# A change to a kernel

A Trainium2 kernel in raw Bass. Each change is traced through the code before it is run; then its result is given, and at the end why.

## The inputs

From the reference program:

~~~python
kernel_name = 'mk_decoder_postln_d2_seqx_r8_01f5c1'
~~~

The reference program's inputs, by name, type and shape:

~~~text
x: float32 [32, 128, 128]
ctx_1024: float32 [32, 128, 128]
L0_attn_Wq: float32 [24, 128]
L0_attn_Wk: float32 [24, 128]
L0_attn_Wv: float32 [128, 128]
L0_attn_Wo: float32 [128, 128]
L0_attn_scale: float32 []
L0_xattn_ln_gamma: float32 [128]
L0_xattn_ln_beta: float32 [128]
L0_xattn_w_q: float32 [128, 1024]
L0_xattn_w_kv: float32 [128, 2048]
L0_xattn_w_out: float32 [1024, 128]
L0_xattn_b_out: float32 [128]
L0_xattn_gate: float32 [1]
L0_ffn_router_w: float32 [128, 8]
L0_ffn_gate_proj: float32 [8, 128, 352]
L0_ffn_up_proj: float32 [8, 128, 352]
L0_ffn_down_proj: float32 [8, 352, 128]
L1_attn_W_in: float32 [400, 128]
L1_attn_conv_w: float32 [384, 4]
L1_attn_conv_b: float32 [384]
L1_attn_A_param: float32 [16]
L1_attn_dt_bias: float32 [16]
L1_attn_W_out: float32 [128, 128]
L1_xattn_Wq_c: float32 [128, 128]
L1_xattn_bq_c: float32 [128]
L1_xattn_Wk_s: float32 [128, 128]
L1_xattn_bk_s: float32 [128]
L1_xattn_Wv_s: float32 [128, 128]
L1_xattn_bv_s: float32 [128]
L1_xattn_Wq_s: float32 [128, 128]
L1_xattn_bq_s: float32 [128]
L1_xattn_Wk_c: float32 [128, 128]
L1_xattn_bk_c: float32 [128]
L1_xattn_Wv_c: float32 [128, 128]
L1_xattn_bv_c: float32 [128]
L1_xattn_Wg: float32 [128, 256]
L1_xattn_bg: float32 [128]
L1_ffn_Wr: float32 [128, 8]
L1_ffn_br: float32 [8]
L1_ffn_W1: float32 [8, 128, 512]
L1_ffn_b1: float32 [8, 512]
L1_ffn_W2: float32 [8, 512, 128]
L1_ffn_b2: float32 [8, 128]
~~~

## The kernel

This version passes the check below. Parts that the changes do not touch are left out, as marked.

~~~python
from contextlib import ExitStack
import numpy as np
import concourse.bass as bass
from concourse import mybir
F32 = mybir.dt.float32
F32R = mybir.dt.float32r
BF16 = mybir.dt.bfloat16
I32 = mybir.dt.int32
U32 = mybir.dt.uint32
ALU = mybir.AluOpType
ACT = mybir.ActivationFunctionType
AX = mybir.AxisListType
NB = 32
HB = 16
NT = 39
# ... lines 16 to 25 left out
C_E, C_DD, C_MQ, C_MK, C_N0 = 0, 256, 512, 513, 514
# ... lines 27 to 34 left out
C_N = C_J + 40
def constants():
# ... lines 37 to 60 left out
    c[:, C_MQ] = np.where((p % 32) // 6 == 1, -1.0, 0.0)
    c[:, C_MK] = np.where((p % 32) // 3 % 2 == 1, -1.0, 0.0)
    return c
class Prog:
# ... lines 65 to 68 left out
    def add(self, eng, fn, wait, inc, step=1):
        waits = []
        for t in wait:
            if t is not None and self.seen.get((eng, t[0]), 0) < t[1]:
                self.seen[(eng, t[0])] = t[1]
                waits.append(t)
        if inc is not None:
            inc = (inc.split(".")[0] if step == 1 else inc) + "." + eng
        if inc is not None and inc not in self.sems:
            self.sems[inc] = self.ctx.enter_context(self.nc.semaphore(inc.replace(".", "_")))
            self.count[inc] = 0
        self.q[eng].append((waits, fn, inc, step))
# ... lines 81 to 84 left out
    def play(self, eng, e):
        for waits, fn, inc, step in self.q[eng]:
            for n, v in waits:
                e.wait_ge(self.sems[n], v)
            ins = fn(e)
            if inc is not None:
                ins.then_inc(self.sems[inc], step)
def build(nc, a, out):
    with ExitStack() as ctx:
        P = Prog(nc, ctx)
        def mm(o, lhsT, rhs, start=True, stop=True, wait=(), inc=None):
            return P.add("pe", lambda e: e.matmul(o, lhsT, rhs, start=start, stop=stop,
                                                  skip_group_check=True), wait, inc)
        def tp(o, i, wait=(), inc=None):
            return P.add("pe", lambda e: e.transpose(o, i, ident), wait, inc)
        def tt(o, x, y, op, wait=(), inc=None, eng="dve"):
            return P.add(eng, lambda e: e.tensor_tensor(o, x, y, op), wait, inc)
        def ts(o, x, s1, s2, op0, op1=None, wait=(), inc=None, eng="dve"):
            if op1 is None:
                return P.add(eng, lambda e: e.tensor_scalar(o, x, s1, None, op0), wait, inc)
            return P.add(eng, lambda e: e.tensor_scalar(o, x, s1, s2, op0, op1), wait, inc)
        def stt(o, x, s, y, op0, op1, wait=(), inc=None):
            return P.add("dve", lambda e: e.scalar_tensor_tensor(out=o, in0=x, scalar=s, in1=y, op0=op0, op1=op1),
                         wait, inc)
        def red(o, x, op, wait=(), inc=None, neg=False):
            return P.add("dve", lambda e: e.tensor_reduce(o, x, AX.X, op, negate=neg), wait, inc)
        def scan(o, x, y, wait=(), inc=None):
            return P.add("dve", lambda e: e.tensor_tensor_scan(o, x, y, 0.0, ALU.mult, ALU.add), wait, inc)
        def cp(o, x, wait=(), inc=None, eng="dve"):
            if eng == "act":
                return P.add("act", lambda e: e.activation(o, x, ACT.Copy), wait, inc)
            return P.add(eng, lambda e: e.tensor_copy(o, x), wait, inc)
        def rcp(o, x, wait=(), inc=None):
            return P.add("dve", lambda e: e.reciprocal(o, x), wait, inc)
        def act(o, x, f, wait=(), inc=None, bias=0.0, scale=1.0, accum=None):
            if accum is None:
                return P.add("act", lambda e: e.activation(o, x, f, bias=bias, scale=scale), wait, inc)
            return P.add("act", lambda e: e.activation(o, x, f, bias=bias, scale=scale, accum_out=accum), wait, inc)
        def fill(o, v, wait=(), inc=None, eng="dve"):
            return P.add(eng, lambda e: e.memset(o, v), wait, inc)
        def dma(o, x, wait=(), inc=None, eng="sp"):
            return P.add(eng, lambda e: e.dma_start(o, x), wait, inc, 16)
# ... lines 127 to 140 left out
        XT = at("XT", NB * 128)[:, :]
        CT = at("CT", NB * 128)[:, :]
        KON = at("KON", C_N)[:, :]
        PAR = at("PAR", S_N + 64)[:, :]
        ident = KON[:, C_ID:C_ID + 128]
# ... lines 146 to 160 left out
        HI = [at(f"HI{i}", 512, F32R, off=r2 + 40960 + 2048 * i)[:, :] for i in range(2)]
        KS = [at(f"KS{i}", 512, F32R, off=r2 + 45056 + 2048 * i)[:, :] for i in range(2)]
# ... lines 163 to 169 left out
        WQA = at("WQA", 256, off=r4)[:, :].rearrange("p (t c) -> p t c", t=2)
        WKA = at("WKA", 256, off=r4 + 1024)[:, :].rearrange("p (t c) -> p t c", t=2)
        WVA = at("WVA", 256, off=r4 + 2048)[:, :]
        AHI = at("AHI", 2048, F32R, off=r4 + 8192)[:, :].rearrange("p (h c) -> p h c", h=16)
        WOA = at("WOA", 256, off=r4 + 3072)[:, :].rearrange("p (t c) -> p t c", t=2)
        QA = [at(f"QA{i}", 1024, F32R, off=r2 + 16384 + 4096 * i)[:, :].rearrange("p (t n) -> p t n", t=2) for i in range(2)]
        VA = [at(f"VA{i}", 256, off=r2 + 24576 + 1024 * i)[:, :] for i in range(4)]
        PP = [at(f"PP{i}", 512)[:, :].rearrange("p (j s) -> p j s", j=4) for i in range(4)]
        PP += [at(f"PP{i}", 512, off=r2 + 28672 + 2048 * (i - 4))[:, :].rearrange("p (j s) -> p j s", j=4) for i in (4, 5)]
        depth = {"A": 6, "B": 4, "E": 4}
# ... lines 180 to 195 left out
        bank = [t[:, :] for t in PS]
        rel = {}
        def last(key):
            return rel.get(key, [])
        WQR = at("WQR", 128, off=r3 + 12288)[:, :]
        t_kon0 = dma(KON[0:128, 0:C_N0], a["kon"][:, 0:C_N0], inc="ld.kon0", eng="act")
        t_par = dma(PAR[:, 0:S_N], a["par"], inc="ld.par")
        t_wqr = dma(WQR[0:24, :], a["wqr"], inc="ld.wqr")
        t_wk = dma(WKA, a["wk"], inc="ld.wk")
        t_kon1 = dma(KON[:, C_N0:C_N1], a["kon"][:, C_N0:C_N1], inc="ld.kon1", eng="act")
        t_wv = dma(WVA, a["wv"], inc="ld.wv", eng="act")
        t_xt, t_x = [], []
        for c in range(8):
            t_xt.append(dma(XT[:, 512 * c:512 * c + 512], a["xT"][:, 512 * c:512 * c + 512], inc=f"ld.xt{c}"))
# ... lines 210 to 212 left out
            t_x.append(dma(X[:, 4 * c:4 * c + 4, :], a["x"][:, 4 * c:4 * c + 4, :], inc=f"ld.x{c}"))
# ... lines 214 to 217 left out
        t_mf = stt(MF[0:24, :], KON[0:24, C_E:C_E + 256], PAR[0:24, S_SCALE:S_SCALE + 1],
                   KON[0:24, C_DD:C_DD + 256], ALU.mult, ALU.add, wait=[t_par, t_kon0], inc="A.mf")
        t = mm(bank[7][:, 0:256], WQR[0:24, :], MF[0:24, :], wait=[t_mf, t_wqr], inc="A.wq")
        t_wq = cp(WQA, bank[7][:, 0:256].rearrange("p (t c) -> p t c", t=2), wait=[t], inc="A.wqc")
        rel["Y"] = [t_wq]
        t_mfr = t
        cp(identb, ident, wait=[t_kon1], inc="k.bf")
        for j in range(4):
            t_bf = cp(maskb[:, 128 * j:128 * j + 128], KON[:, C_MASK:C_MASK + 128], inc="k.bf")
        t_sw = fill(SW[:, 0:1], -0.5, inc="k.sw", eng="pool")
        nln = [0]
        def ln_stats(z, wait):
            k = nln[0] % 12
            nln[0] += 1
            t = P.add("dve", lambda e: e.bn_stats(ST[k][:, 0:6], z), list(wait) + last(("ln", k)), "ln.st")
            t = P.add("dve", lambda e: e.bn_aggr(MV[k][:, 0:2], ST[k][:, 0:6]), [t], "ln.ag")
            t = ts(MV[k][:, 2:3], MV[k][:, 1:2], EPS, None, ALU.add, wait=[t], inc="ln.ep")
            t = tt(MV[k][:, 3:4], MV[k][:, 2:3], SW[:, 0:1], ALU.pow, wait=[t, t_sw], inc="ln.pw", eng="pool")
            return k, t
        def ln_apply(o, z, st, wait, inc):
            k, t = st
            t = ts(o, z, MV[k][:, 0:1], MV[k][:, 3:4], ALU.subtract, ALU.mult, wait=list(wait) + [t], inc=inc)
            rel[("ln", k)] = [t]
            return t
        def sm_max(ph, u, sb, t_s):
            k = u % depth[ph]
            return red(MX[:, k, :], sb, ALU.max, wait=[t_s] + last(("MX", k)), inc=ph + ".max", neg=True)
        def sm_exp(ph, u, sb, t_m):
            k = u % depth[ph]
            for j in range(4):
                t = act(PP[k][:, j, :], sb[:, j, :], ACT.Exp, bias=MX[:, k, j:j + 1],
                        accum=SM[:, k, j:j + 1],
                        wait=([t_m] + last(("PP", k)) + last(("SM", k))) if j == 0 else (),
                        inc=ph + ".exp")
            rel[("MX", k)] = [t]
            return t
        def sm_rec(ph, u, t_e):
            k = u % depth[ph]
            t = rcp(RS[:, k, :], SM[:, k, :], wait=[t_e] + last(("RS", k)), inc=ph + ".rec")
            rel[("SM", k)] = [t]
            return t
        def sm_nrm(ph, u, t_r):
            k = u % depth[ph]
            t = tt(PP[k], PP[k], RS[:, k, :].unsqueeze(2).broadcast_to((128, 4, 128)), ALU.mult,
                   wait=[t_r], inc=ph + ".nrm", eng="pool")
            rel[("RS", k)] = [t]
            return t
        def sm_tp(ph, u, tb, t_n, free):
            k = u % depth[ph]
            for j in range(4):
                t = tp(tb[:, 128 * j:128 * j + 128], PP[k][:, j, :], wait=([t_n] + free) if j == 0 else (),
# ... lines 269 to 295 stand in the diff
                if c == 0:
                    k = cp(KB[0][r, t, :, j, :], src, wait=[g, t_kb[0]], inc="A.kd")
                else:
                    k = dma(KB[c % 2][r, t, :, j, :].bitcast(F32), src.bitcast(F32),
                            wait=[g, t_kb[c % 2]] + last(("KB", c % 2)), inc=f"A.kd{c % 2}{t}")
            rel[("KS", t)] = [k]
# ... lines 302 to 311 stand in the diff
            b, t = u // 2, u % 2
            c = b // 4
            sb = bank[u % 2]
            mm(sb, identb, maskb, start=True, stop=False,
               wait=[t_bf, tA["q", c, t], tA["k", c, t]] + last(("S", u % 2)))
            g = mm(sb, QA[c % 2][:, t, 128 * (b % 4):128 * (b % 4) + 128], KB[c % 2][:, t, b % 4, :, :],
                   start=False, stop=True, inc="A.s")
            if u % 8 == 7:
                rel[("QA", c % 2)] = [g]
                rel[("KB", c % 2)] = [g]
            s3 = sb.rearrange("p (j s) -> p j s", j=4)
            g = sm_max("A", u, s3, g)
            g = sm_exp("A", u, s3, g)
            rel[("S", u % 2)] = [g]
            tA["e", u] = g
        def A_norm(u):
            tA["n", u] = sm_nrm("A", u, sm_rec("A", u, tA["e", u]))
        def A_T(u):
            tb = bank[(2, 6)[u % 2]]
            g = sm_tp("A", u, tb, tA["n", u], last(("T", u % 2)))
            g = cp(PT[u % 3], tb.rearrange("p (j s) -> p j s", j=4), wait=[g] + last(("PT", u % 3)), inc="A.pt",
                   eng="act")
            rel[("T", u % 2)] = [g]
            tA["pt", u] = g
        def A_AV(u):
            b, t = u // 2, u % 2
            for j in range(4):
                g = mm(bank[4][32 * j:32 * j + 32, 128 * t:128 * t + 128],
                       VA[b % 4][:, 128 * t + 32 * j:128 * t + 32 * j + 32], PT[u % 3][:, j, :],
                       wait=([tA["pt", u], tA["v", b]] + (last("O") if t == 0 else [])) if j == 0 else (),
                       inc="A.av" if j == 3 else None)
            rel[("PT", u % 3)] = [g]
            if t == 1:
                rel[("VA", b % 4)] = [g]
                g = cp(OT[b % 2][:, 0:256], bank[4][:, 0:256], wait=[g] + last(("OT", b % 2)), inc="A.ot", eng="dve")
                rel["O"] = [g]
                tA["ot", b] = g
        def A_out(b):
            for t in range(2):
                g = mm(bank[7][:, 0:128], OT[b % 2][:, 128 * t:128 * t + 128], WOA[:, t, :], start=(t == 0),
                       stop=(t == 1), wait=([tA["ot", b], t_wo] + last("Y")) if t == 0 else (),
                       inc="A.y" if t else None)
            rel[("OT", b % 2)] = [g]
            g = tt(X[:, b, :], bank[7][:, 0:128], X[:, b, :], ALU.add, wait=[g, t_x[b // 4]], inc="A.z")
            rel["Y"] = [g]
            tA["ln", b] = ln_stats(X[:, b, :], [g])
        def A_ln(b):
            g = ln_apply(X[:, b, :], X[:, b, :], tA["ln", b], [], "A.x1")
            tA["x1", b] = g
            tA["ln2", b] = ln_stats(X[:, b, :], [g])
        def A_ln2(b):
            g = ln_apply(XH[b % 4], X[:, b, :], tA["ln2", b], last(("XH", b % 4)), "A.xh")
            tA["xh", b] = g
            tA["xb", b] = tt(X[:, b, :], X[:, b, :], BT, ALU.add, wait=[g, t_bt], inc="A.xb", eng="pool")
        def A_xn(b):
            m = 7
            g = tp(bank[m][:, 0:128], XH[b % 4], wait=[tA["xh", b]] + last("Y"), inc="A.xt")
            rel[("XH", b % 4)] = [g]
            tA["xt_pe"] = g
            g = ts(XT[:, 128 * b:128 * b + 128], bank[m][:, 0:128], PAR[:, S_GAMMA:S_GAMMA + 1],
                   PAR[:, S_BETA:S_BETA + 1], ALU.mult, ALU.add, wait=[g] + last(("XT", b)), inc="A.xn")
# ... lines 373 to 382 stand in the diff
            m = m_bank()
            for j in range(4):
                h = 4 * k + j
                g = mm(bank[m][:, 128 * j:128 * j + 128], WQT[:, h, :], WKT[:, h, :],
                       wait=([t_wqt, t_wkt] + last(("M", m))) if j == 0 else (), inc="B.ah" if j == 3 else None)
            rel["WQT"] = [g]
            x = bank[m].rearrange("p (h c) -> p h c", h=4)
            g = act(AHI[:, 4 * k:4 * k + 4, :], x, ACT.Copy, scale=0.125, wait=[g], inc="B.ahc")
            g = stt(AL[:, 4 * k:4 * k + 4, :], x, 0.125, AHI[:, 4 * k:4 * k + 4, :].bitcast(F32), ALU.mult, ALU.subtract, wait=[g],
                    inc="B.ahc")
            rel[("M", m)] = [g]
            tA["ah", k] = g
        tB = {}
        def parts(o, x, wait):
            g = cp(o[0], x, wait=wait, inc="B.hi", eng="act")
            return tt(o[1], x, o[0].bitcast(F32), ALU.subtract, wait=[g], inc="B.lo", eng="pool")
        def mm3(o, lhsT, rhs, wait, inc):
            mm(o, lhsT[0], rhs[0], start=True, stop=False, wait=wait)
            mm(o, lhsT[0], rhs[1], start=False, stop=False)
            return mm(o, lhsT[1], rhs[0], start=False, stop=True, inc=inc)
        def B_parts(c):
            k, n = c % 2, slice(256 * c, 256 * c + 256)
            tB["xr", c] = parts((XR[k][:, 0, :], XR[k][:, 1, :]), XT[:, n],
                                [tA["xn", 2 * c], tA["xn", 2 * c + 1]] + last(("XR", k)))
            tB["cr", c] = parts((CR[k][:, 0, :], CR[k][:, 1, :]), CT[:, n], [t_ct] + last(("CR", k)))
        def B_q(c, k):
            m = m_bank()
            for j in range(2):
                h = 2 * k + j
                g = mm3(bank[m][:, 256 * j:256 * j + 256], (AHI[:, h, :], AL[:, h, :]),
                        (XR[c % 2][:, 0, :], XR[c % 2][:, 1, :]),
                        ([tA["ah", h // 4], tB["xr", c]] + last(("M", m))) if j == 0 else (), "B.q" if j else None)
            rel[("XR", c % 2)] = [g]
            g = cp(QB[c % 2][:, 2 * k:2 * k + 2, :], bank[m].rearrange("p (h t) -> p h t", h=2),
                   wait=[g] + last(("QB", c % 2)) + last("WQT"), inc="B.qc", eng="act" if k % 2 else "dve")
            rel[("M", m)] = [g]
            tB["q", c, k] = g
        def B_v(c, k):
            m = m_bank()
            b, n = slice(128 * (k // 2), 128 * (k // 2) + 128), slice(512 * (k % 2), 512 * (k % 2) + 512)
            g = mm3(bank[m], (CR[c % 2][:, 0, b], CR[c % 2][:, 1, b]), (WVH[:, n], WVL[:, n]),
                    [tB["cr", c], tB["wv"]] + last(("M", m)), "B.v")
            rel[("CR", c % 2)] = [g]
            g = cp(VB[c % 2][:, k // 2, n], bank[m],
                   wait=[g] + last(("VB", c % 2)), inc="B.vc", eng="act" if k % 2 else "dve")
            rel[("M", m)] = [g]
            tB["v", c, k] = g
        def jobs(c):
            q = [lambda k=k: B_q(c, k) for k in range(8)]
            v = [lambda k=k: B_v(c, k) for k in range(4)]
            return q[0:2] + v[0:1] + q[2:4] + v[1:2] + q[4:6] + v[2:3] + q[6:8] + v[3:4]
# ... lines 434 to 440 stand in the diff
                j = i - lag
                if j >= 0 and j % 2 == 0 and j // 2 < NB:
                    fn(j // 2)
        NA = NU + 6
        for i in range(NA):
            if i < NU:
                A_S(i)
            if i < NU:
                if i % 2 == 0:
                    A_v(i // 2)
            if i == 9:
                t_wqt = dma(WQT, a["wqT"], inc="ld.wqt")
                t_wkt = dma(WKT, a["wkT"], inc="ld.wkt")
                t_ct = dma(CT, a["cT"], inc="ld.ct")
# ... lines 455 to 462 stand in the diff
                A_T(i - 4)
            if 6 <= i < NU + 6:
                A_AV(i - 6)
            A_tail(i)
# ... lines 467 to 472 stand in the diff
            if 1 <= i <= NU:
                A_norm(i - 1)
# ... lines 475 to 482 stand in the diff
                first_jobs.pop(0)()
        a_pe = last(("VA", (NB - 1) % 4)) + last(("KB", 1))
# ... lines 485 to 492 stand in the diff
        t_bf2 = cp(oneb, KON[:, C_ONE:C_ONE + 128], inc="k.bf", eng="act")
        def B_S(u):
            c, bb, hq = u // 8, (u // 4) % 2, u % 4
            b = 2 * c + bb
            sb = bank[u % 2]
            for j in range(4):
                h = 4 * hq + j
                g = mm(sb[:, 128 * j:128 * j + 128], QB[c % 2][:, h, 128 * bb:128 * bb + 128],
                       CT[:, 128 * b:128 * b + 128],
                       wait=([t_ct, tB["q", c, 2 * hq], tB["q", c, 2 * hq + 1]] + last(("S", u % 2)))
                       if j == 0 else (), inc="B.s" if j == 3 else None)
            if u % 8 == 7:
                rel[("QB", c % 2)] = [g]
            s3 = sb.rearrange("p (j s) -> p j s", j=4)
            g = sm_max("B", u, s3, g)
            g = sm_exp("B", u, s3, g)
            rel[("S", u % 2)] = [g]
            tB["e", u] = g
        def B_norm(u):
            tB["n", u] = sm_nrm("B", u, sm_rec("B", u, tB["e", u]))
        def B_T(u):
            tb = bank[2 + u % 2]
            g = sm_tp("B", u, tb, tB["n", u], last(("T", u % 2)))
            g = cp(PT[u % 3], tb.rearrange("p (j s) -> p j s", j=4), wait=[g] + last(("PT", u % 3)), inc="B.pt",
                   eng="dve")
            rel[("T", u % 2)] = [g]
            tB["pt", u] = g
        def B_AV(u):
            c, bb, hq = u // 8, (u // 4) % 2, u % 4
            b = 2 * c + bb
            for j in range(4):
                h = 4 * hq + j
                g = mm(bank[4][64 * (j % 2):64 * (j % 2) + 64, 128 * (j // 2):128 * (j // 2) + 128],
                       VB[c % 2][:, bb, 64 * h:64 * h + 64], PT[u % 3][:, j, :],
                       wait=([tB["pt", u], tB["v", c, 2 * bb + hq // 2]] + last("O")) if j == 0 else (),
                       inc="B.av" if j == 3 else None)
            rel[("PT", u % 3)] = [g]
            tB["av_pe"] = g
            if u % 8 == 7:
                rel[("VB", c % 2)] = [g]
            g = cp(OT[b % 2][:, 256 * hq:256 * hq + 256], bank[4][:, 0:256],
                   wait=[g] + (last(("OT", b % 2)) if hq == 0 else []), inc="B.ot", eng="dve")
            rel["O"] = [g]
            tB["ot", b] = g
        def B_out(b):
            for k in range(8):
                g = mm(bank[7][:, 0:128], OT[b % 2][:, 128 * k:128 * k + 128], WOB[:, k, :], start=(k == 0),
                       stop=(k == 7), wait=([tB["ot", b], t_wob] + last("Y")) if k == 0 else (),
# ... lines 541 to 543 left out
            g = tt(X[:, b, :], bank[7][:, 0:128], X[:, b, :], ALU.add, wait=[g, tA["xb", b]], inc="B.z")
# ... lines 545 to 548 left out
        def B_tp(b):
            m = m_bank()
            g = tp(bank[m][:, 0:128], X[:, b, :], wait=[tB["x2", b]] + last(("M", m)), inc="B.xt")
            g = cp(XH[b % 4], bank[m][:, 0:128], wait=[g] + last(("XH", b % 4)), inc="B.xtc", eng="act")
# ... lines 553 to 555 left out
        def B_route(b):
            m = m_bank()
# ... lines 558 to 560 left out
            g = cp(SC[:, b, :], bank[m][:, 0:8], wait=[g], inc="B.rc")
# ... lines 562 to 575 left out
        xs = [nc.dram_tensor(f"xs{h}", [NT * 128, 128], F32, kind="Internal").ap() for h in range(2)]
        ys = [nc.dram_tensor(f"ys{h}", [NT * 128, 128], F32, kind="Internal").ap() for h in range(2)]
        t_z = fill(BTZ, 0.0, inc="k.z", eng="pool")
        t_xz = [dma(xs[h].rearrange("(t p) c -> p t c", p=128), BTZ.unsqueeze(1).broadcast_to((128, NT, 128)),
                    wait=[t_z], inc=f"C.xz{h}", eng="act") for h in range(2)]
        tC = {}
        def route(h):
# ... lines 583 to 587 left out
            e8 = KON[:, C_E8:C_E8 + 8].unsqueeze(1).broadcast_to((128, HB, 8))
# ... lines 589 to 591 left out
            g = red(m1, s, ALU.max, wait=[tB["r", HB * h + HB - 1], tA["xn", NB - 1]] + last("route"), inc=n)
# ... lines 593 to 599 left out
            for oh, m, v in ((oh1, mp, mv), (oh2, m2, mv2)):
                src = p if oh is oh1 else t1
                if oh is oh2:
                    g = stt(RW[3], RW[1], -2.0, RW[0], ALU.mult, ALU.add, wait=[g], inc=n)
# ... lines 604 to 608 left out
                g = tt(t2, t2, e8, ALU.mult, wait=[g], inc=n)
# ... lines 610 to 615 left out
            m = m_bank()
# ... lines 617 to 621 left out
            g = cp(excl, bank[m][:, 0:128], wait=[g, k], inc=n)
            g = cp(eb(cnt), bank[m][:, 128:256].rearrange("p (b e) -> p e b", e=8), wait=[g], inc=n)
# ... lines 624 to 628 left out
            g = tt(WR[h][:, 0, :], mp, RV[:, 6, :], ALU.mult, wait=[g], inc=n)
            g = tt(WR[h][:, 1, :], m2, RV[:, 6, :], ALU.mult, wait=[g], inc=n)
            yield
            g = scan(incl, KON[:, C_RST:C_RST + 128], cnt, wait=[g], inc=n)
# ... lines 633 to 639 left out
            g = cp(nt, NTI, wait=[g], inc=n)
            yield
            g = scan(tend, KON[:, C_ONE:C_ONE + 8], nt, wait=[g], inc=n)
            g = tt(tst, tend, nt, ALU.subtract, wait=[g], inc=n)
            yield
            g = ts(tst, tst, 128.0, None, ALU.mult, wait=[g], inc=n)
# ... lines 646 to 649 left out
            for k, oh in enumerate((oh1, oh2)):
                g = tt(t1, oh, v3(excl), ALU.mult, wait=[g], inc=n)
                yield
                g = red(RV[:, 10, :], t1, ALU.add, wait=[g], inc=n)
                g = cp(POS[h][:, k, :], RV[:, 10, :], wait=[g], inc=n)
                yield
            tC["pos", h] = g
            te = RTE[0:1, 0:NT * 8].rearrange("p (j e) -> p j e", e=8)
            g = tt(te, KON[0:1, C_J:C_J + NT].unsqueeze(2).broadcast_to((1, NT, 8)),
                   tend[0:1, :].unsqueeze(1).broadcast_to((1, NT, 8)), ALU.is_ge, wait=[g], inc=n)
            yield
            g = red(RTE[0:1, 320:320 + NT], te, ALU.add, wait=[g], inc=n)
            yield
            g = ts(TE[h][0:1, 0:NT], RTE[0:1, 320:320 + NT], 7.0, None, ALU.min, wait=[g], inc=n)
            tC["te", h] = g
            rel["route"] = [g]
            yield
        def scatter(h):
            for b in range(HB * h, HB * h + HB):
                for k in range(2):
                    idx = POS[h][:, k, b - HB * h:b - HB * h + 1]
                    tC["sc", h] = P.add("pool", lambda e, idx=idx, b=b: e.indirect_dma_start(
                        xs[h], bass.IndirectOffsetOnAxis(ap=idx, axis=0), X[:, b, :], None),
                        [tC["pos", h], tB["x2", b], t_xz[h]], f"C.sc{h}", 16)
                    yield
        def steps(gens):
            for g in gens:
                yield from g()
        WS = [at(f"WS{k}", WE, off=o_pt if k == 3 else r3 + 4608 * k)[:, :] for k in range(4)]
        HS = [at(f"HS{k}", 384, off=o_ot + 1536 * k)[:, :] for k in range(2)]
        AC = [at(f"AC{k}", 384, off=o_ot + 3072 + 1536 * k)[:, :] for k in range(2)]
        HS0 = [at(f"HSB{k}", 384, off=r0 + 1536 * k)[:, :] for k in range(2)]
        AC0 = [at(f"ACB{k}", 384, off=r0 + 3072 + 1536 * k)[:, :] for k in range(2)]
        def q_end():
            return [r for k in range(2) for n in ("XR", "CR") for r in last((n, k))]
        regs = {}
        def staged(o, w, width, idx, wait, inc):
            def fn(e):
                if "r" not in regs:
                    regs["r"] = e.alloc_register("expert")
                e.reg_load(regs["r"], idx)
                v = e.snap(regs["r"], min_val=0, max_val=7)
                return e.tensor_copy(o, w[:, bass.ds(v * width, width)])
            return P.add("dve", fn, wait, inc)
        def C_load(t):
            h, j, k = t // NT, t % NT, t % 4
            tC["xs", t] = dma(XS[k], xs[h][128 * j:128 * j + 128, :],
                                 wait=[tC["sc", h]] + q_end() + last(("XS", k)), inc=f"C.xs{k}")
        def C_T(t):
            bk = 1 + t % 2
            g = tp(bank[bk][:, 384:512], XS[t % 4], wait=[tC["xs", t]] + last(("GU", bk)), inc="C.t")
            rel[("XS", t % 4)] = [g]
            g = cp(XST[t % 2], bank[bk][:, 384:512], wait=[g] + last(("XST", t % 2)), inc="C.tc", eng="act")
            rel[("GU", bk)] = [g]
            tC["xt", t] = g
        def C_W(t):
            h, j = t // NT, t % NT
# ... lines 707 to 713 stand in the diff
                bk = 1 + 2 * u + t % 2
                for f in range(3):
                    g = mm(bank[bk][:, 128 * f:128 * f + 128], WS[t % 4][:, 384 * u + 128 * f:384 * u + 128 * f + 128],
                           XST[t % 2], wait=([tC["xt", t], tC["ws", t]] + last(("GU", bk))) if f == 0 else (),
                           inc="C.gu" if f == 2 else None)
                if u == 0:
                    if t < TS:
                        s = act(hs, bank[bk][:, 0:384], ACT.Silu, wait=[g] + last(("HS", t % 2)), inc="C.si")
                    else:
                        s = act(hs, bank[bk][:, 0:384], ACT.Tanh, scale=0.5, wait=[g] + last(("HS", t % 2)), inc="C.si")
                        s = stt(hs, hs, 1.0, bank[bk][:, 0:384], ALU.add, ALU.mult, wait=[s], inc="C.si")
                    rel[("GU", bk)] = [s]
            rel[("XST", t % 2)] = [g]
            g = tt(ac, hs, bank[3 + t % 2][:, 0:384], ALU.mult, wait=[s, g] + last(("AC", t % 2)),
                   inc="C.ac")
            rel[("GU", 3 + t % 2)] = [g]
            rel[("HS", t % 2)] = [g]
            tC["ac", t] = g
        def C_D(t):
            h, j = t // NT, t % NT
            ac = AC0[t % 2] if t < 4 else AC[t % 2]
            for f in range(3):
                g = mm(bank[7][:, 0:128], ac[:, 128 * f:128 * f + 128],
                       WS[t % 4][:, 768 + 128 * f:768 + 128 * f + 128], start=(f == 0), stop=(f == 2),
                       wait=([tC["ac", t]] + last("CY")) if f == 0 else (), inc="C.d" if f == 2 else None)
            rel[("WS", t % 4)] = [g]
            rel[("AC", t % 2)] = [g]
            tC["d_pe"] = g
            k = t % 4
            g = act(YS[k], bank[7][:, 0:128], ACT.Copy, wait=[g] + last(("YS", k)), inc="C.yc", scale=0.5 if t >= TS else 1.0)
            rel["CY"] = [g]
            tC["y_act"] = g
            g = dma(ys[h][128 * j:128 * j + 128, :], YS[k], wait=[g], inc=f"C.ys{k}", eng="act")
            rel[("YS", k)] = [g]
            tC["ys", h, k] = g
        def experts():
            n = 2 * NT
            for i in range(n + 5):
                if i < n:
                    C_load(i)
                if i >= 5:
                    C_D(i - 5)
                if 1 <= i < n + 1:
                    C_W(i - 1)
                if 3 <= i < n + 3:
                    C_GU(i - 3)
                if 2 <= i < n + 2:
                    C_T(i - 2)
# ... lines 762 to 768 left out
        for i in range(NU + EB):
# ... lines 770 to 775 left out
            if i < NU:
                if i % 8 == 0 and i // 8 + 1 < NB // 2:
                    todo = jobs(i // 8 + 1)
                if i % 8 == 4 and i // 8 + 2 < NB // 2:
                    B_parts(i // 8 + 2)
                if i == NU - 8:
                    t_wc.append(dma(WCt[:, 0:3072], a["we"][:, 0:3072],
# ... lines 783 to 791 left out
            for fn, lag in ((B_route, 11), (B_tp, 10), (B_ln, 8), (B_out, 7)):
                j = i - lag
                if j >= 0 and j % 4 == 0 and j // 4 < NB:
                    fn(j // 4)
# ... lines 796 to 798 left out
            if i == NU + 2:
                rel["DT"] = last(("S", 0))
                for k, key in ((1, ("S", 1)), (2, ("T", 0)), (3, ("T", 1)), (4, "O")):
# ... lines 802 to 809 left out
        def gather(b):
            h, k = b // HB, b % 4
            for n in range(2):
                idx = POS[h][:, n, b - HB * h:b - HB * h + 1]
                g = P.add("pool", lambda e, idx=idx, n=n: e.indirect_dma_start(
# ... lines 815 to 817 left out
        def combine(b, g):
            h, k = b // HB, b % 4
            g = stt(X[:, b, :], GA[k][:, 0, :], WR[h][:, 0, b % HB:b % HB + 1], X[:, b, :], ALU.mult, ALU.add,
                    wait=[g], inc="C.z")
            g = stt(X[:, b, :], GA[k][:, 1, :], WR[h][:, 1, b % HB:b % HB + 1], X[:, b, :], ALU.mult, ALU.add,
# ... lines 823 to 843 left out
        SEL = KON[:, C_SEL:C_SEL + 1024].rearrange("p (b c) -> p b c", b=8)
        ones = KON[:, C_ONE:C_ONE + 128]
# ... lines 846 to 848 left out
        def D_tp(b):
            m = m_bank()
            g = tp(bank[m][:, 0:128], X[:, b, :], wait=[tC["x3", b]] + last(("M", m)), inc="D.xt")
            g = cp(X3T[b % 4], bank[m][:, 0:128], wait=[g, tB["av_pe"]] + last(("X3T", b % 4)), inc="D.xtc", eng="act")
# ... lines 853 to 859 left out
        def D_conv():
            m = m_bank()
# ... lines 862 to 865 left out
            g = cp(XP[:, :, 3:131], bank[m][:, 0:384].rearrange("p (k s) -> p k s", k=3), wait=[g, t_xp], inc="S")
            rel[("M", m)] = [g]
            tD["conv"] = g
        def ssd():
            g = tD["conv"]
            for k in range(3):
                w = S_CW + 4 * k
                g = ts(CO[:, k, :], XP[:, k, 0:128], PAR[:, w:w + 1], PAR[:, S_CB + k:S_CB + k + 1], ALU.mult, ALU.add,
                       wait=[g, t_xp], inc="S")
                for i in range(1, 4):
                    g = stt(CO[:, k, :], XP[:, k, i:i + 128], PAR[:, w + i:w + i + 1], CO[:, k, :], ALU.mult, ALU.add,
                            wait=[g], inc="S")
                if k == 0:
                    c = tt(CM, CO[:, 0, :].unsqueeze(1).broadcast_to((128, 16, 128)),
                           KON[:, C_HM:C_HM + 16].unsqueeze(2).broadcast_to((128, 16, 128)), ALU.mult,
# ... lines 881 to 883 left out
            m = m_bank()
            k = tp(bank[m][:, 0:128], CO[:, 2, :], wait=[g] + last(("M", m)), inc="S")
            k = cp(XTK, bank[m][:, 0:128], wait=[k], inc="S")
# ... lines 887 to 891 left out
            u = tt(CU[0:16, :, :], DW[2][0:16, :].unsqueeze(1).broadcast_to((16, 16, 128)),
                   KON[0:16, C_I16:C_I16 + 16].unsqueeze(2).broadcast_to((16, 16, 128)), ALU.mult,
                   wait=[tD["cum", 0], t_kon, t_cu] + b_end, inc="S")
            m = m_bank()
            q = P.add("pe", lambda e, o=bank[m][:, 0:16]: e.transpose(o, DW[2][0:16, :], ident[0:16, 0:16]),
                      [tD["cum", 0]] + last(("M", m)), "S")
            q = ts(CUT, bank[m][:, 0:16], -1.0, None, ALU.mult, wait=[q], inc="S")
# ... lines 899 to 902 left out
            for n in range(6):
                if 2 <= n:
                    hg = n - 2
                    m = m_bank()
# ... lines 907 to 911 left out
                    y = cp(Y0[:, 32 * hg:32 * hg + 32], bank[m][:, 0:32], wait=[y, tB["av_pe"]], inc="S")
                    rel[("M", m)] = [y]
                if 1 <= n < 5:
                    hg = n - 1
                    m = m_bank()
                    x = mm(bank[m], CO[:, 1, :], CM[:, 4 * hg:4 * hg + 4, :], wait=[c, g] + last(("M", m)), inc="S")
                    w[hg] = tt(EL[hg % 3], EL[hg % 3], bank[m].rearrange("p (j l) -> p j l", j=4), ALU.mult,
                               wait=[x, d[hg]], inc="S")
                    rel[("M", m)] = [w[hg]]
                if n < 4:
                    m = m_bank()
# ... lines 923 to 930 left out
            m = m_bank()
            y = tp(bank[m][:, 0:128], Y0, wait=[y] + last(("M", m)), inc="S")
            y = cp(Y0T, bank[m][:, 0:128], wait=[y], inc="S")
# ... lines 934 to 936 left out
        def dgroup(g):
            n = "D.n"
            x = stt(DW[1], RN[g], -1.0, RN[g], ALU.mult, ALU.max, wait=[tD["dtb", g]] + last("DW"), inc=n)
# ... lines 940 to 943 left out
            x = stt(DW[0], RN[g], 0.0, DW[1], ALU.max, ALU.add, wait=[x], inc=n)
            x = ts(DW[0], DW[0], PAR[:, S_AP:S_AP + 1], None, ALU.mult, wait=[x], inc=n)
# ... lines 946 to 953 left out
            x = scan(DW[3], ones, DW[0], wait=[x, tA["xb", NB - 1]], inc=n)
            yield
            x = tt(DW[1], DW[1], DW[3], ALU.mult, wait=[x, y], inc=n)
# ... lines 957 to 960 left out
        def front(bs):
            st = {}
            n = len(bs)
            for i in range(n + 8):
# ... lines 965 to 973 left out
                if 7 <= i < n + 7:
                    b = bs[i - 7]
                    D_dt(b)
                    if b == 0:
                        D_conv()
                        squeue.append(ssd())
                    if b % 8 == 7:
# ... lines 981 to 983 left out
                        queue.append(dgroup(b // 8))
# ... lines 985 to 989 left out
        def D_expand(v):
            m = m_bank()
# ... lines 992 to 995 left out
            g = tt(DO[v % 2], bank[m][:, 0:256].rearrange("p (j s) -> p j s", j=2),
                   Y0T.unsqueeze(1).broadcast_to((128, 2, 128)), ALU.mult,
# ... lines 998 to 1000 left out
        def D_out(v):
            m = m_bank()
# ... lines 1003 to 1016 left out
        def D_x4t(v):
            m = m_bank()
# ... lines 1019 to 1022 left out
            g = cp(XT[:, 256 * v:256 * v + 256], bank[m][:, 0:256],
# ... lines 1024 to 1027 left out
        def beside(i):
            if i < NT - 1:
                for _ in range(2 if i < 24 else 3):
                    next(bg, None)
            elif i == NT - 1:
# ... lines 1033 to 1035 left out
            elif i >= NT + 5:
                next(fr, None)
                from_queue()
                if ("y0" in tD and ("rn", 1) in tD) or D_next[0]:
                    for fn, n in ((D_x4t, 3), (D_out, 1), (D_ln, 2), (D_expand, 0)):
                        if 0 <= D_next[0] - n < NB // 4:
                            fn(D_next[0] - n)
# ... lines 1043 to 1045 left out
        for i in ex:
# ... lines 1047 to 1051 left out
            if 16 <= i < 24:
                e = i - 16
                t_wf.append(dma(WFt[:, WF * e:WF * e + WF], a["wf"][:, WF * e:WF * e + WF],
# ... lines 1055 to 1071 left out
        c_end = [tC["ac", 2 * NT - 1], tC["d_pe"], tC["y_act"]] + [tC["ys", 1, q] for q in range(4)]
        SCL = float(1.0 / np.sqrt(np.float32(128.0)))
        t_nbg = ts(PAR[:, S_N + 1:S_N + 2], PAR[:, S_BG:S_BG + 1], 0.5, None, ALU.mult, wait=[t_par], inc="E.nbg")
# ... lines 1075 to 1079 left out
        def E_qk(v):
            x4 = XT[:, 256 * v:256 * v + 256]
# ... lines 1082 to 1084 left out
            m = m_bank()
            mm(bank[m][:, 0:256], WX[:, 0, :], x4, wait=xw + last(("M", m)))
            g = mm(bank[m][:, 256:512], WX[:, 3, :], cx, inc="E.q")
            g0 = ts(EQ[r][:, 0, :], bank[m][:, 0:256], par(S_BQC), SCL, ALU.add, ALU.mult,
                    wait=[g] + last(("EQ", r)) + c_end, inc="E.qc")
            tE["q", v] = ts(EQ[r][:, 1, :], bank[m][:, 256:512], par(S_BQS), SCL, ALU.add, ALU.mult, inc="E.qc")
            rel[("M", m)] = [tE["q", v]]
            m = m_bank()
# ... lines 1093 to 1097 left out
        def E_v(v):
            x4 = XT[:, 256 * v:256 * v + 256]
            cx = CT[:, 256 * v:256 * v + 256]
            r = v % 3
            m = m_bank()
# ... lines 1103 to 1106 left out
            tE["v", v] = cp(EV[r], bank[m].rearrange("p (j c) -> p j c", j=4), wait=[g] + last(("EV", r)) + c_end,
                            inc="E.vc", eng="act")
# ... lines 1109 to 1124 left out
        def E_T(v):
            g = sm_tp("E", v, bank[3], tE["n", v], last("ET"))
            g = cp(PT[v % 3], bank[3].rearrange("p (j s) -> p j s", j=4), wait=[g] + last(("PT", v % 3)), inc="E.pt",
# ... lines 1128 to 1143 left out
        def E_gate(v):
            m = m_bank()
# ... lines 1146 to 1153 left out
        def E_mix(v):
            g = stt(ED[v % 2], EX[v % 2], 1.0, ED[v % 2], ALU.add, ALU.mult, wait=[tE["ex", v], tE["d", v]], inc="E.m")
            rel[("EX", v % 2)] = [g]
            g = stt(ED[v % 2], ED[v % 2], 0.5, EC[v % 2][:, 1, :], ALU.mult, ALU.add, wait=[g], inc="E.m")
            rel[("EC", v % 2)] = [g, tE["g", v]]
            g = tt(EZ[v % 2], ED[v % 2], XT[:, 256 * v:256 * v + 256], ALU.add, wait=[g] + last(("EZ", v % 2)) + c_end,
# ... lines 1160 to 1162 left out
        def E_tp(v):
            m = m_bank()
# ... lines 1165 to 1168 left out
            g = cp(X[:, 2 * v:2 * v + 2, :], bank[m][:, 0:256].rearrange("p (j s) -> p j s", j=2),
# ... lines 1170 to 1179 left out
        def F_top(v):
            m = m_bank()
# ... lines 1182 to 1191 left out
        def F_score(v):
            m = m_bank()
# ... lines 1194 to 1198 left out
            for j in range(2):
# ... lines 1200 to 1202 left out
                q = stt(s, bank[m][0:1, 8 * j:8 * j + 8], 1.0 / 128, PAR[0:1, S_BR:S_BR + 8], ALU.mult, ALU.add,
# ... lines 1204 to 1206 left out
                q = P.add("dve", lambda e, k=k: e.max(FS[0:1, 4 + k, :], FS[0:1, k, :]), [q], "F.t")
                q = P.add("dve", lambda e, k=k: e.max_index(FI[0:1, k, :], FS[0:1, 4 + k, :], FS[0:1, k, :]),
# ... lines 1209 to 1223 left out
        def F_out(b):
            w, k = WSF[b % 3], b % 2
            m = m_bank()
# ... lines 1227 to 1231 left out
            g = stt(FZ[k], bank[m][:, 0:128], w[:, 1028:1029], X5T[b % 8], ALU.add, ALU.add,
# ... lines 1233 to 1237 left out
        def F_tp(b):
            m = m_bank()
            g = tp(bank[m][:, 0:128], FZ[b % 2], wait=[tF["z", b]] + last(("M", m)), inc="F.zt")
            rel[("FZ", b % 2)] = [g]
            g = cp(X[:, b, :], bank[m][:, 0:128], wait=[g, tF["xt", b // 2]], inc="F.zc", eng="act")
# ... lines 1243 to 1252 left out
        ring.append(2)
        NV = NB // 2
        def first(fn):
            return lambda v: fn(2 * v)
        def second(fn):
            return lambda v: fn(2 * v + 1)
        def both(fn):
            return lambda v: (fn(2 * v), fn(2 * v + 1))
        def later(fn):
            return lambda v: fn(v) if v >= NB // 4 else None
# ... lines 1263 to 1266 left out
        for s in range(2, NV + 12):
# ... lines 1268 to 1270 left out
            for fn, lag in plan:
                if 0 <= s - lag < NV:
                    fn(s - lag)
            next(fr, None)
            next(fr, None)
            if ("dtb", 3) in tD and 0 not in ring:
                rel[("M", 0)] = last("DT")
                ring.append(0)
        finish(P, nc, dma, X, out, [], [tF["st"]])
def finish(P, nc, dma, X, out, toks, done=None):
    if done is None:
        done = [dma(out.rearrange("b t c -> t b c"), X, wait=toks, inc="st")]
    P.add("sp", lambda e: e.nop(), done, None)
    with nc.Block() as blk:
        @blk.sync
        def _(e):
            P.play("sp", e)
        @blk.scalar
        def _(e):
            P.play("act", e)
        @blk.vector
        def _(e):
            P.play("dve", e)
        @blk.gpsimd
        def _(e):
            P.play("pool", e)
        @blk.tensor
        def _(e):
            P.play("pe", e)
def layouts(i):
    f = np.float32
    def pad_heads(w, times):
        n = w.shape[0] // 8
        o = np.zeros((128, 8, 32), f)
        o[:, :, :n * times] = np.tile(w.T.reshape(128, 8, n), (1, 1, times))
# ... lines 1306 to 1314 left out
    par[:, S_CB:S_CB + 3] = i["L1_attn_conv_b"].reshape(3, 128).T
    for k, n in enumerate(("bq_c", "bk_s", "bv_s", "bq_s", "bk_c", "bv_c", "bg")):
# ... lines 1317 to 1322 left out
    wo[:, :16] = i["L0_attn_Wo"].T.reshape(8, 16, 128)
# ... lines 1324 to 1332 left out
    for b in range(8):
        wdt[:, b, b, :] = win[384:400].T
# ... lines 1335 to 1338 left out
    wf[:, :, 1028] = i["L1_ffn_b2"].T
    wg = i["L1_xattn_Wg"]
    wx = np.stack([i["L1_xattn_" + n].T for n in ("Wq_c", "Wk_s", "Wv_s", "Wq_s", "Wk_c", "Wv_c")]
                  + [wg[:, :128].T, wg[:, 128:].T], 1)
    return {
# ... lines 1344 to 1349 left out
        "wqT": i["L0_xattn_w_q"].T.reshape(16, 64, 128).transpose(1, 0, 2),
        "wkT": wkv[:, :1024].T.reshape(16, 64, 128).transpose(1, 0, 2),
# ... lines 1352 to 1355 left out
        "wod": i["L1_attn_W_out"].T, "wx": wx, "wf": wf.reshape(128, 8 * WF),
# ... lines 1357 to 1368 left out
~~~

## The check

Each version is built for the chip and then run in the instruction-level simulator with its race detector on. The run must end, and the outputs must be finite and agree with the reference within bounds. A version can fail by a data race, a semaphore race, a deadlock, NaN or inf, wrong values, a read of memory that it has not written, or a refusal by the build. The simulator fills memory that was never written with NaN and refuses most reads of bytes that still belong to an earlier tile.

## Change 1, to the kernel above

~~~diff
--- before.py
+++ after.py
@@ -269,27 +269,31 @@
                        inc=ph + ".tp" if j == 3 else None)
             rel[("PP", k)] = [t]
             return t
-        nM, ring = [0], [5]
+        nM, ring = [0], [5, 3]
         def m_bank():
             k = ring[nM[0] % len(ring)]
             nM[0] += 1
             return k
         tA = {}
         def A_q(c, t):
-            g = mm(bank[3], WQA[:, t, :], XT[:, 512 * c:512 * c + 512], wait=[t_wq, t_xt[c]] + last("P"), inc="A.q")
-            tA["qh", c, t] = cp(HI[0], bank[3], wait=[g] + last(("HI", 0)), inc="A.hi", eng="act")
+            m = tA["qm", c, t] = m_bank()
+            g = mm(bank[m], WQA[:, t, :], XT[:, 512 * c:512 * c + 512], wait=[t_wq, t_xt[c]] + last(("M", m)), inc="A.q")
+            tA["qh", c, t] = cp(HI[0], bank[m], wait=[g] + last(("HI", 0)), inc="A.hi", eng="act")
         def A_q2(c, t):
-            g = stt(QA[c % 2][:, t, :], HI[0].bitcast(F32), KON[:, C_MQ:C_MQ + 1], bank[3], ALU.mult, ALU.add,
+            m = tA["qm", c, t]
+            g = stt(QA[c % 2][:, t, :], HI[0].bitcast(F32), KON[:, C_MQ:C_MQ + 1], bank[m], ALU.mult, ALU.add,
                     wait=[tA["qh", c, t]] + last(("QA", c % 2)), inc="A.qc")
-            rel["P"] = rel[("HI", 0)] = [g]
+            rel[("M", m)] = rel[("HI", 0)] = [g]
             tA["q", c, t] = g
         def A_k(c, t):
-            g = mm(bank[3], WKA[:, t, :], XT[:, 512 * c:512 * c + 512], wait=[t_wk, t_xt[c]] + last("P"), inc="A.k")
-            tA["kh", c, t] = cp(HI[1], bank[3], wait=[g] + last(("HI", 1)), inc="A.hi", eng="act")
+            m = tA["km", c, t] = m_bank()
+            g = mm(bank[m], WKA[:, t, :], XT[:, 512 * c:512 * c + 512], wait=[t_wk, t_xt[c]] + last(("M", m)), inc="A.k")
+            tA["kh", c, t] = cp(HI[1], bank[m], wait=[g] + last(("HI", 1)), inc="A.hi", eng="act")
         def A_k2(c, t):
-            g = stt(KS[t], HI[1].bitcast(F32), KON[:, C_MK:C_MK + 1], bank[3], ALU.mult, ALU.add,
+            m = tA["km", c, t]
+            g = stt(KS[t], HI[1].bitcast(F32), KON[:, C_MK:C_MK + 1], bank[m], ALU.mult, ALU.add,
                     wait=[tA["kh", c, t]] + last(("KS", t)), inc="A.kc")
-            rel["P"] = rel[("HI", 1)] = [g]
+            rel[("M", m)] = rel[("HI", 1)] = [g]
             for j in range(4):
                 r = slice(32 * j, 32 * j + 32)
                 src = KS[t][r, :].rearrange("p (b s) -> p b s", b=4)
@@ -302,10 +306,10 @@
             tA["k", c, t] = k
         def A_v(b):
             m = m_bank()
-            g = mm(bank[m][:, 0:256], XT[:, 128 * b:128 * b + 128], WVA, wait=[t_wv, t_xt[b // 4]] + last(("M", m)),
-                   inc="A.v")
+            v = bank[m][:, 0:256]
+            g = mm(v, XT[:, 128 * b:128 * b + 128], WVA, wait=[t_wv, t_xt[b // 4]] + last(("M", m)), inc="A.v")
             rel[("XT", b)] = [g]
-            g = cp(VA[b % 4], bank[m][:, 0:256], wait=[g] + last(("VA", b % 4)), inc="A.vc", eng="act")
+            g = cp(VA[b % 4], v, wait=[g] + last(("VA", b % 4)), inc="A.vc", eng="act")
             rel[("M", m)] = [g]
             tA["v", b] = g
         def A_S(u):
@@ -373,10 +377,10 @@
             rel["Y"] = [g]
             tA["xn", b] = g
         for t in range(2):
+            A_k(0, t)
             A_q(0, t)
+            A_k2(0, t)
             A_q2(0, t)
-            A_k(0, t)
-            A_k2(0, t)
         t_tg = act(PAR[:, S_N:S_N + 1], PAR[:, S_GATE:S_GATE + 1], ACT.Tanh, wait=[t_par], inc="B.tg")
         t_bt = ts(BT, BT, PAR[:, S_N:S_N + 1], None, ALU.mult, wait=[t_tg, t_bo], inc="B.bt")
         def B_ah(k):
@@ -434,7 +438,7 @@
         NU = 2 * NB
         sched = {}
         for c in range(1, 8):
-            for n, (fn, t) in enumerate(((A_k, 0), (A_k, 1), (A_q, 0), (A_q, 1))):
+            for n, (fn, t) in enumerate(((A_k, 0), (A_q, 0), (A_k, 1), (A_q, 1))):
                 sched[max(8 * c - 9 + 2 * n, n)] = (fn, c, t)
         def A_tail(i):
             for fn, lag in ((A_xn, 13), (A_ln2, 11), (A_ln, 9), (A_out, 8)):
@@ -455,8 +459,6 @@
                 t_kon = dma(KON[:, C_N1:C_N], a["kon"][:, C_N1:C_N], inc="ld.kon")
                 t_wvb = dma(WVB, a["wvb"], wait=[t_mfr], inc="ld.wvb")
                 t_wob = dma(WOB, a["wob"], wait=[t_mfr], inc="ld.wob")
-            if i in (27, 31, 35, 39):
-                B_ah((27, 31, 35, 39).index(i))
             if i == 50:
                 t_wob = ts(WOB, WOB, PAR[:, S_N:S_N + 1], None, ALU.mult, wait=[t_tg, t_wob], inc="B.wob", eng="pool")
             if 4 <= i < NU + 4:
@@ -467,6 +469,8 @@
             if i - 1 in sched:
                 fn, c, t = sched[i - 1]
                 (A_k2 if fn is A_k else A_q2)(c, t)
+            if i in (27, 31, 35, 39):
+                B_ah((27, 31, 35, 39).index(i))
             if i in sched:
                 fn, c, t = sched[i]
                 fn(c, t)
@@ -475,8 +479,8 @@
             if i == NU - 7:
                 for k in (0, 1):
                     rel[("XR", k)] = rel[("CR", k)] = last(("KB", 0))
+                B_parts(0)
                 tB["wv"] = parts((WVH, WVL), WVB, [t_wvb] + last(("KB", 0)))
-                B_parts(0)
                 B_parts(1)
                 first_jobs = jobs(0)
             elif i > NU - 7:
@@ -485,8 +489,8 @@
         rel[("QB", 1)] = a_pe + last(("VA", 2))
         rel[("VB", 1)] = last(("HI", 0)) + last(("HI", 1)) + last(("KS", 0)) + last(("KS", 1))
         rel[("M", 6)] = last(("T", 1))
-        rel[("T", 1)] = last("P")
-        ring.append(6)
+        rel[("T", 1)] = last(("M", 3))
+        ring[:] = [5, 6]
         for j in range(4):
             cp(masksb[:, 128 * j:128 * j + 128], KON[:, C_MASKS:C_MASKS + 128], wait=[t_kon], eng="act")
         cp(trib, KON[:, C_TRI:C_TRI + 128], eng="act")
@@ -707,7 +711,7 @@
             tC["ws", t] = staged(WS[t % 4], WCt, WE, TE[h][0:1, j:j + 1],
                                  [tC["te", h]] + t_wc + last(("WS", t % 4)) + q_end()
                                  + ([tB["ot", NB - 1], tB["y_pe"]] if t >= 2 else []), "C.ws")
-        TS = NT + 18
+        TS = NT + 20
         def C_GU(t):
             hs, ac = (HS0[t % 2], AC0[t % 2]) if t < 4 else (HS[t % 2], AC[t % 2])
             for u in range(2):
~~~

### Trace

1. The diff, in order.
 - `ring` becomes `[5, 3]`. A_q, A_k and their second halves take PSUM bank m from `m_bank()`, store it under `"qm"`/`"km"`, and release `("M", m)` in place of `"P"`.
 - A_v names its slice `v`.
 - The prelude order becomes k, q, k2, q2.
 - The `sched` order becomes k0, q0, k1, q1.
 - B_ah moves after the second halves, in the same iterations.
 - B_parts(0) moves before the WVH/WVL parts.
 - `("T", 1)` takes `last(("M", 3))`, and the ring becomes `[5, 6]`.
 - TS rises from NT+18 to NT+20.

2. Who else touches banks 3 and 5 in phase A? A_S uses banks 0 and 1, A_T uses `bank[(2, 6)[u % 2]]`, A_AV uses bank 4, and A_out, A_xn and the WQA product use bank 7. Bank 3 formerly belonged to A_q/A_k under `"P"`. It now belongs to the ring, so `("M", 3)` names every user of it.

3. The main suspicion: A_q draws a bank at i but records its release only in A_q2 at i+1. Can another `m_bank()` call in between get the same bank with a stale release? The prelude by hand:
 - Indices 0 to 3 give k(0,0) bank 5, q(0,0) bank 3, k(0,1) bank 5, q(0,1) bank 3.
 - k2(0,0) and q2(0,0) are both emitted before k(0,1) draws bank 5, so the wait on `last(("M", 5))` finds k2's token. q(0,1) likewise finds q2(0,0)'s token for bank 3.

4. The loop's first trips. For c=1 the keys are max(-1,0)=0, then 1, 3, 5; later chunks give 8c-9+2n, all odd.
 - i=0: A_v(0) draws index 4, bank 5, and releases it at its own act copy. A_k(1,0) draws index 5, bank 3.
 - i=1: no A_v. `if i - 1 in sched` runs A_k2(1,0), releasing bank 3. Then A_q(1,0) draws index 6, bank 5.
 - i=2: A_v(1) draws index 7, bank 3, whose last token is k2(1,0). A_q2 then releases bank 5.
 - i=3: A_k(1,1) draws index 8, bank 5, whose token is q2(1,0).
 So exactly one draw falls inside each open span, and with two banks it gets the other one.

5. A middle trip with B_ah, i=27. The key is odd (c=4, n=2: 32-9+4=27). At i=26, A_v draws and the i=25 job is released. At 27, `i - 1` = 26 is not in sched, so B_ah draws with nothing open and sets `rel[("M", m)]` to its stt token. Then A_k(4,1) draws the other bank. At i=28, A_v(14) draws the bank of B_ah and waits for that stt. The extra draw only flips the parity. The cases 31, 35 and 39 have the same form.

6. The last trips. c=7 has keys 47, 49, 51, 53, and q2(7,1) is emitted at i=54. After that only A_v (to i=62) and the first B jobs from i=58 draw banks, and each sets its release inside its own body. No open span remains.

7. Do two engines meet in one bank? In A_q the matmul waits on the bank's last token, the ACT copy waits on `g`, and the DVE stt waits on `tA["qh", c, t]` before reading the same bank. The next matmul there waits on the stt, which already lies after the ACT read. The Trainium skill says that different engines on one bank and quadrant collide, reads included; this chain keeps PE, ACT and DVE apart. In B_ah the stt also waits on the ACT copy. In A_v the token is the ACT copy itself.

8. HI, KS, QA and KB under the new order. HI[0] belongs to q and HI[1] to k; each copy waits on its own `last(("HI", ..))`, set by the matching second half before the next first half is emitted. QA[c%2] is last read by chunk c-2 at u=8c-9; A_q2(c,0) is emitted at 8c-6, so `rel[("QA", ..)]` is already there. KB is written by A_k2(c,0) at 8c-8, one iteration after A_S(8c-9) set its token. The q and k tokens for c are all present by 8c-2, before A_S(8c) looks them up. KS[t] waits on the last of four DMAs through a cumulative count on `A.kd{c%2}{t}`, and the next group on that semaphore waits on KB, hence on readers that needed the full count.

9. First reads in the prelude. A_k(0,0) now comes first and waits on `t_wk` and `t_xt[0]`. A_k2 reads `KON[:, C_MK]`, column 513, inside the kon0 load (up to 514); the DVE queue already waited on t_kon0 for t_mf. The copy to KB[0] waits on `t_kb[0]`. Nothing unwritten is read.

10. XT. `rel[("XT", b)]` holds only A_v's matmul, although A_q and A_k read XT too. A_xn(b) is emitted at i=2b+13, and its DVE write waits on a PE transpose issued after those matmuls. The skill states that matmuls start and complete in program order, so this closes.

11. B_parts(0) before WVH/WVL. `rel[("XR", k)] = rel[("CR", k)] = last(("KB", 0))` is set just above. The tokens xn(0), xn(1), t_ct and t_wvb exist by i=57. The pool subtraction waits on the ACT copy, which waits on the rel. `add` drops a wait only if the same engine has seen at least that value earlier, so the swap moves waits without losing any.

12. Handover to phase B. Bank 3 goes to B_T for odd u with `rel[("T", 1)] = last(("M", 3))`, which covers A_v, A_q/A_k and any early B job that used it. Bank 6 enters with `rel[("M", 6)] = last(("T", 1))`, assigned before T1 is overwritten. Is any `"P"` reader left? None is printed; the omitted lines cannot be judged. The ring contents afterwards are 5 and 6, the same as the old append gave.

13. Deadlock: every wait names a token already returned, so it points to an earlier-emitted instruction, and each queue plays in emission order. No cycle can form.

14. TS: C_GU chooses Silu or (tanh+1)·x by `t < TS`, and C_D scales by 0.5 for `t >= TS`. Both use the same name, so tiles NT+18 and NT+19 move to Silu with scale 1.0. Values agree within activation accuracy. `rel[("GU", bk)]` takes the Silu token as it does for earlier tiles.

15. Operands: the stt still has one PSUM input and its per-partition scalar in SBUF, only with another bank number. That is legal.

16. Weighing: no fault was found. The riskiest access is the draw of a bank while an A_q/A_k product is still open. It is closed by the odd sched keys with a single A_v between, together with `rel[("M", m)] = rel[("HI", 0)] = [g]` emitted before the bank comes round. The forecast is a pass, with some doubt left for the omitted lines.

Verdict before the run: it passes the check (chance of passing: 88 in 100).

### Result

The version passed the check.

## Why change 1 passed

A near version failed with a data race:

~~~text
PsumBankConflict: PSUM bank conflict (core 0): Activation READ(bank5) and the earlier PE WRITE(bank5) both use PSUM bank 5, partitions 0-31, and nothing orders them: the earlier instruction is PE instruction #309 and engine Activation is only synchronized with PE instructions through #302.
Prior Instruction I-11976 :  PE Matmult out=[dt.float32@bank5_set+384:[[512, 128], [1, 128]]] in=[dt.float32@WKT_139_set+384:[[2048, 64], [1, 128]], dt.float32@WQT_138_set+384:[[2048, 64], [1, 128]]] start_tensor_calc=True stop_tensor_calc=True tile_size=(64, 128) tile_position=(0, 0)  update:S[B_pe]++1
[cut]
~~~

From that version to this one:

~~~diff
--- before.py
+++ after.py
@@ -460,6 +460,4 @@
                 t_wvb = dma(WVB, a["wvb"], wait=[t_mfr], inc="ld.wvb")
                 t_wob = dma(WOB, a["wob"], wait=[t_mfr], inc="ld.wob")
-            if i in (28, 32, 36, 40):
-                B_ah((28, 32, 36, 40).index(i))
             if i == 50:
                 t_wob = ts(WOB, WOB, PAR[:, S_N:S_N + 1], None, ALU.mult, wait=[t_tg, t_wob], inc="B.wob", eng="pool")
@@ -472,4 +470,6 @@
                 fn, c, t = sched[i - 1]
                 (A_k2 if fn is A_k else A_q2)(c, t)
+            if i in (27, 31, 35, 39):
+                B_ah((27, 31, 35, 39).index(i))
             if i in sched:
                 fn, c, t = sched[i]
@@ -712,5 +712,5 @@
                                  [tC["te", h]] + t_wc + last(("WS", t % 4)) + q_end()
                                  + ([tB["ot", NB - 1], tB["y_pe"]] if t >= 2 else []), "C.ws")
-        TS = NT + 18
+        TS = NT + 20
         def C_GU(t):
             hs, ac = (HS0[t % 2], AC0[t % 2]) if t < 4 else (HS[t % 2], AC[t % 2])
~~~

A_q and A_k leave their bank open from the draw until the second half, one iteration later, records `rel[("M", m)]`. With `ring` at `[5, 3]`, the code is safe only if no second draw falls inside that span, because a token not yet recorded cannot be waited for.

From i=1 until the first `B_ah`, each iteration draws once, at index i+5. In the passing version at i=27, `B_ah` draws index 32, bank 5, with nothing open. A_k(4,1) then draws 33, bank 3, and A_v(14) at i=28 draws 34, bank 5, waiting for the stt of `B_ah`. The line `if i in (27, 31, 35, 39):`, placed before `if i in sched:`, keeps this.

The near version called `B_ah` at 28. There A_k(4,1) holds index 32, bank 5; A_v(14) takes 33, bank 3; `B_ah` takes 34, bank 5, before A_k2(4,1) is emitted. Its matmuls wait only on an older token.

The message shows this: a PE write to bank 5 from WQT and WKT at offset 384, so j=3, against an Activation read synchronized only through PE #302. The reader is likely A_k(4,1)'s copy into `HI[1]`; the message does not name it. The draw rule comes from the code, the conflict from the message. The Trainium skill also says that two engines in one bank and quadrant collide.

The trace in hindsight. The forecast was right. Step 5 decided it: B_ah at 27 draws with no open product, and A_v(14) waits for its stt.

Step 4 is false in "exactly one draw falls inside each open span": A_k(1,0), drawn at i=0, has none, since A_k2(1,0) runs at i=1 before A_q(1,0) draws. One is the maximum, so the conclusion stands. Step 16's "odd sched keys" overlooks key 0.

Step 12 left any `"P"` reader in omitted lines open, and step 14 took the agreement of Silu and the tanh form without numbers. The pass settles both for the check only; the chip was not run.

To carry over. When products that stay open across iterations join a rotating ring of PSUM banks, number every draw between a product's draw and the recording of its release, including occasional callers, and check that none returns to the same bank.
